# A change to a kernel

A Trainium2 kernel in raw Bass. Each change is traced through the code before it is run; then its result is given, and at the end why.

## The inputs

From the reference program:

~~~python
kernel_name = 'mk_hybrid_d1_jaxref_r4_f06ae2'
~~~

The reference program's inputs, by name, type and shape:

~~~text
L0_attn_a_hidden_states: float32 [2, 1024, 1024]
L0_attn_a_Wq: float32 [1024, 1024]
L0_attn_a_Wk: float32 [256, 1024]
L0_attn_a_Wv: float32 [256, 1024]
L0_attn_a_Wo: float32 [1024, 1024]
L0_attn_b_Wq: float32 [1024, 1024]
L0_attn_b_bq: float32 [1024]
L0_attn_b_Wk: float32 [1024, 1024]
L0_attn_b_bk: float32 [1024]
L0_attn_b_Wv: float32 [1024, 1024]
L0_attn_b_bv: float32 [1024]
L0_attn_b_Wo: float32 [1024, 1024]
L0_attn_b_bo: float32 [1024]
L0_ffn_weight: float32 [1024, 1024]
L0_ffn_lora_A: float32 [8, 1024, 16]
L0_ffn_lora_B: float32 [8, 16, 1024]
L0_ffn_gw1: float32 [32, 1024]
L0_ffn_gb1: float32 [32]
L0_ffn_ln_gamma: float32 [32]
L0_ffn_ln_beta: float32 [32]
L0_ffn_gw2: float32 [8, 32]
L0_ffn_gb2: float32 [8]
~~~

## The kernel

This version passes the check below. Parts that the changes do not touch are left out, as marked.

~~~python
# ... lines 1 to 10 stand in the diff
BATCH, SEQ, DM = 2, 1024, 1024
NH, HD = 32, 32
HG = P // HD
NG = NH // HG
NT = SEQ // P
KT = DM // P
NTOK = BATCH * NT
TOP = 128
E, R = 8, 16
# ... lines 20 to 26 stand in the diff
TR_LN = 2 * NT
TR_UNIT = [HG * -(-(i + 1) // 4) + 1 for i in range(NT)]
TR_GROUP = sum(TR_UNIT)
# ... lines 30 to 35 stand in the diff
        self.sem, self.base, self.n, self.credit = sem, 0, 0, credit
    def at(self, base):
        self.base, self.n = base, 0
    def mark(self, ins):
        ins.then_inc(self.sem, 1)
        self.n += 1
# ... lines 42 to 48 stand in the diff
            return ctx.enter_context(nc.sbuf_tensor(name, shape, dt))
        def sem(name):
            return ctx.enter_context(nc.semaphore(name))
        ident = sb("ident", [P, P])
        ident16 = sb("ident16", [P, P], BF16)
# ... lines 54 to 59 stand in the diff
        PJ = ctx.enter_context(nc.psum_tensor("PJ", [P, 512], F32))
        PV = ctx.enter_context(nc.psum_tensor("PV", [P, 512], F32))
        def carve():
            at = [0]
# ... lines 64 to 80 left out
        WT = take(KT, P)
        NXT = take(3, SEQ)
        SH = take(2, SEQ)
        NXV = take(NT, P)
# ... lines 85 to 103 stand in the diff
        ln_sd = small[:, 144:160]
# ... lines 105 to 110 stand in the diff
                              fx=[sem(f"fx{k}") for k in range(4)], fw=[sem(f"fw{k}") for k in range(4)])
# ... lines 112 to 121 stand in the diff
        def layer(L, topk, src, dst, rope):
            pre = "L0_attn_a_" if L == "A" else "L0_attn_b_"
            return dict(
                s=layer_sems(L), topk=topk, src=src, dst=dst, rope=rope, bias=(L == "B"), gqa=(L == "A"),
                Wq=I[pre + "Wq"], Wk=I[pre + "Wk"], Wv=I[pre + "Wv"], Wo=I[pre + "Wo"],
# ... lines 127 to 130 left out
        A = layer("A", True, x_in, x1, "half")
        B = layer("B", False, x2, x3, "pairs")
        PIECES = [(kind, m, k) for m in range(3) for kind in ("wt", "mm") for k in range(2)] + [("vt", 2, 0), ("vt", 2, 1)]
        assert len(PIECES) == PJ_GROUP
        def apart(eng):
            eng.sem_inc(s0["apart"], 1)
        def att_sync(sp, L):
# ... lines 138 to 143 stand in the diff
                    apart(sp)
                    if L["gqa"] and m:
                        for c in range(HG):
                            sp.dma_start(W_stage[HD * c:HD * c + HD, m, :],
                                         w[bass.ds(g * HD, HD), :]).then_inc(s["w"][m], 16)
                    else:
                        sp.dma_start(W_stage[:, m, :], w[bass.ds(g * P, P), :]).then_inc(s["w"][m], 16)
                    if L["bias"]:
                        bias = L["b"][m].rearrange("(n o) -> n o", o=1)
                        sp.dma_start(bias_st[:, m:m + 1], bias[bass.ds(g * P, P), :]).then_inc(s["w"][m], 16)
            with sp.Fori(0, BATCH) as b:
# ... lines 155 to 158 left out
                if L["bias"]:
                    sp.wait_ge(s["w_free"][0], (b + 1) * NG + 1)
                    apart(sp)
                    sp.dma_start(bo_row, I["L0_attn_b_bo"].rearrange("(a n) -> a n", a=1)).then_inc(s["bo"], 16)
                sp.wait_ge(s["rinv_ready"], (b + 1) * (NG * NT))
                apart(sp)
                for ro in range(KT):
                    if ro >= 4:
                        sp.wait_ge(s["tr_full"], b * TR_BATCH + (TR_LN + NG * TR_GROUP + 2 * (ro - 3)))
                        apart(sp)
                    sp.dma_start(SEL[:, ro % 4, :], L["Wo"][ro * P:ro * P + P, :]).then_inc(s["wo"][ro % 4], 16)
                sp.wait_ge(s["pv_full"], (b + 1) * (NG * NT))
                apart(sp)
                for t in range(NT + 4):
                    if t >= 4:
                        sp.wait_ge(s["o_free"], b * NT + (t - 4) + 1 + 2)
                        apart(sp)
                        sp.dma_start(L["dst"][bass.ds(b * SEQ + (t - 4) * P, P), :],
                                     EX[:, t % 4, :]).then_inc(s["st"][t % 4], 16)
                    if t < NT:
                        if t >= 4:
                            sp.wait_ge(s["st"][t % 4], b * 32 + (s["slot0"] + 16))
                            apart(sp)
                        sp.dma_start(EX[:, t % 4, :], L["src"][bass.ds(b * SEQ + t * P, P), :]).then_inc(s["xo"][t % 4], 16)
                for k in range(4):
                    sp.wait_ge(s["st"][k], b * 32 + (s["slot0"] + 32))
                    apart(sp)
# ... lines 186 to 192 stand in the diff
            def piece(p, kind, m, k):
                pe.wait_ge(s["pj_free"], pj.base + (pj.n + 1))
                if kind == "wt":
                    if k == 0:
                        pe.wait_ge(s["w"][m], (p + 1) * (16 * ((HG if L["gqa"] and m else 1) + (1 if L["bias"] else 0))))
                    for c in range(4):
                        ins = pe.transpose(PJ[:, c * P:c * P + P], W_stage[:, m, (4 * k + c) * P:(4 * k + c + 1) * P],
                                           ident[:, :])
                        if m and k == 0 and c == 0:
                            ins.then_inc(s["w_free"][m - 1], 1)
                    pj.mark(ins)
                elif kind == "mm":
                    for kt in range(KT):
                        ins = pe.matmul(PJ[:, :], WT[:, kt, :], XT[:, kt, k * 512:k * 512 + 512],
                                        start=(kt == 0), stop=(kt == KT - 1))
                    pj.mark(ins)
                else:
                    for c in range(4):
                        t = 4 * k + c
                        ins = pe.transpose(PJ[:, c * P:c * P + P], NXT[:, 2, t * P:t * P + P], ident[:, :])
# ... lines 213 to 221 stand in the diff
                    for c in range(0, n, 512):
                        w = min(512, n - c)
                        last = c + w == n
                        pe.matmul(S_ring[:, x % 2, c:c + w], q, CUR_QK[HD * h:HD * h + HD, 1, c:c + w],
                                  start=True, stop=not last)
                    pe.matmul(S_ring[:, x % 2, n - P:n], ident16[:, :], future16[:, :],
                              start=False, stop=True).then_inc(s["s_full"], 1)
            def attention(it, g, project):
# ... lines 230 to 240 stand in the diff
                        else:
                            pe.wait_ge(s["e_ready"], it * (HG * NT) + (i * HG + h + 1))
                        for c in range(0, i + 1, 4):
                            slot = tr_slot()
                            for kt in range(c, min(c + 4, i + 1)):
                                ins = pe.transpose(slot[:, (kt - c) * P:(kt - c + 1) * P],
                                                   EX[:, h, kt * P:kt * P + P], ident[:, :])
                            tr.mark(ins)
                    pe.wait_ge(s["tr_free"], tr.base + (tr.n + 2))
                    pe.wait_ge(s["pv_free"], it * NT + (i + 1))
                    for h in range(HG):
                        for kt in range(i + 1):
                            ins = pe.matmul(PV[HD * h:HD * h + HD, 0:P], CUR_V[:, kt, HD * h:HD * h + HD],
                                            PT[:, h * NT + kt, :], start=(kt == 0), stop=(kt == i))
                    ins.then_inc(s["pv_full"], 1)
                    slot = tr_slot()
                    pe.wait_ge(s["rinv_ready"], it * NT + (i + 1))
                    tr.mark(pe.matmul(slot[:, 0:P], rinv, ident[:, :],
                                        start=True, stop=True))
            with pe.Fori(0, BATCH) as b:
# ... lines 261 to 281 left out
                WoT = S_sb.rearrange("p a h n -> p (a h) n")
# ... lines 283 to 291 left out
                pe.wait_ge(s["s_free"], (b + 1) * (NG * NT * HG) + 2)
                pe.wait_ge(s["pv_free"], (b + 1) * (NG * NT) + 1)
                if L["bias"]:
                    pe.wait_ge(s["bo"], b * 16 + 16)
                for t in range(NT):
                    pe.wait_ge(s["o_free"], b * NT + (t + 1))
                    for c in range(2):
                        for kt in range(KT):
                            ins = pe.matmul(S_ring[:, t % 2, c * 512:c * 512 + 512], OT[:, kt, t * P:t * P + P],
                                            WoT[:, kt, c * 512:c * 512 + 512], start=(kt == 0),
                                            stop=(kt == KT - 1 and not L["bias"]))
                        if L["bias"]:
# ... lines 304 to 314 stand in the diff
                act.wait_ge(s["tr_full"], tr.base + (tr.n + 1))
                src = TR_ring[:, tr.n % 2, 0:cols]
                if split:
                    src = src.rearrange("p (c n) -> p c n", n=P)
                tr.mark(act.copy(dst, src))
            def piece(kind, m, k):
                act.wait_ge(s["pj_full"], pj.base + (pj.n + 1))
                if kind == "wt":
                    pj.mark(act.copy(WT[:, 4 * k:4 * k + 4, :], PJ[:, :].rearrange("p (c n) -> p c n", n=P)))
                elif kind == "mm":
                    dst = NXT[:, m, k * 512:k * 512 + 512]
                    if L["bias"]:
                        pj.mark(act.activation(dst, PJ[:, :], ACT.Identity, bias=bias_st[:, m:m + 1]))
                    else:
# ... lines 329 to 367 stand in the diff
                act.wait_ge(s["ln_var"], b + 1)
                act.activation(ln_sd[:, 0:NT], ln_ve[:, 0:NT], ACT.Sqrt).then_inc(s["ln_sd"], 1)
                for t in range(NT):
                    for k in range(2):
                        tr_out(XT[:, 4 * k:4 * k + 4, t * P:t * P + P])
# ... lines 373 to 380 left out
                WoT = S_sb.rearrange("p a h n -> p (a h) n")
# ... lines 382 to 385 left out
        def layer_norm(dve, s, chain, n_tiles, b1, load_wait, tile, eps_to_act, write):
# ... lines 387 to 397 left out
            dve.tensor_scalar(ln_ve[:, 0:n_tiles], ln_mv[:, 0:n_tiles, 1], LN_EPS, None, ALU.add).then_inc(s["ln_var"], 1)
# ... lines 399 to 406 left out
            chain.mark(dve.tensor_scalar(tt, tt, -0.5, 1.5, ALU.mult, ALU.add))
            chain.reached(dve)
            chain.mark(dve.tensor_tensor(r, r, tt, ALU.mult))
            chain.reached(dve)
            if write is not None:
# ... lines 412 to 424 stand in the diff
            def finalize(it, g, i):
                dve.wait_ge(s["pv_full"], it * NT + (i + 1))
                dve.wait_ge(s["tr_free"], ch_tr[0] + (sum(TR_UNIT[:i + 1]) + 2))
                dve.tensor_tensor(OT[:, g, i * P:i * P + P], PV[:, 0:P], Rsb, ALU.mult).then_inc(s["pv_free"], 1)
            def shuffle(p1, m):
                dve.wait_ge(s["pj_free"], p1 * PJ_GROUP + (4 * m + 4 + 1))
# ... lines 431 to 436 stand in the diff
                dve.wait_ge(s["pj_free"], it * PJ_GROUP + (PJ_GROUP + 1))
# ... lines 438 to 484 stand in the diff
                def norm(t):
                    dve.tensor_scalar(XL[:, t, :], XL[:, t, :], ln_mv[:, t, 0:1], ln_r[:, t:t + 1], ALU.subtract,
                                      ALU.mult).then_inc(s["x_norm"], 1)
                layer_norm(dve, s, ch, NT, b + 1, lambda t: dve.wait_ge(s["xl"][t], b * 16 + (s["xl0"] + 16)), lambda t: XL[:, t, :],
                           None, norm)
                assert ch.n == CH_LN, ch.n
                for m in range(2):
                    shuffle(b * NG, m)
# ... lines 493 to 499 stand in the diff
                    dve.wait_ge(s["o_full"], b * NT + (t + 1))
# ... lines 501 to 520 stand in the diff
        FW = take(KT, NCOL)
        F_stage = take(4, DM)
        F_gw1 = take(DM)
# ... lines 524 to 548 left out
        def ffn_layer(n, src, dst):
            s = dict(**{q: sem(f"F{n}_{q}") for q in (
# ... lines 551 to 559 left out
        def ffn_sync(sp, F):
# ... lines 561 to 564 left out
            for ro in range(KT):
                if ro >= 4:
                    sp.wait_ge(s["tr_full"], 2 * (ro - 3))
                sp.dma_start(F_stage[:, ro % 4, :], I[FPRE + "weight"][ro * P:ro * P + P, :]).then_inc(s["wl"][ro % 4], 16)
            sp.dma_start(F_gw1[0:HID, :], I[FPRE + "gw1"]).then_inc(s["gw1"], 16)
            for e in range(E):
                for kt in range(KT):
                    sp.dma_start(FW[:, kt, DM + HID + e * R:DM + HID + e * R + R],
                                 I[FPRE + "lora_A"][e, kt * P:kt * P + P, :]).then_inc(s["loraA"], 16)
            sp.dma_start(F_B, I[FPRE + "lora_B"].rearrange("e r o -> (e r) o")).then_inc(s["misc"], 16)
            for k, nme in enumerate(("gb1", "ln_gamma", "ln_beta", "gb2")):
                w = HID if k < 3 else E
                sp.dma_start(F_row[:, k, 0:w], I[FPRE + nme].partition_broadcast(P)).then_inc(s["misc"], 16)
            sp.dma_start(F_gw2T[0:HID, :], I[FPRE + "gw2"].rearrange("e f -> f e"),
                         allow_slow_non_contiguous=True).then_inc(s["misc"], 16)
            for t in range(NTOK):
                sp.wait_ge(s["l_done"], t + 1)
                sp.dma_start(F["dst"][t * P:t * P + P, :], FX[:, t, :]).then_inc(s["st"], 16)
# ... lines 583 to 666 left out
        def ffn_scalar(act, F):
            s = F["s"]
            tr = Tally(s["tr_free"])
            act.sem_inc(s["tr_free"], 2)
            act.sem_inc(s["a_free"], 2)
            def tr_out(dst, cols=512, parts=P, n=P):
                act.wait_ge(s["tr_full"], tr.base + (tr.n + 1))
                tr.mark(act.copy(dst, TR_ring[0:parts, tr.n % 2, 0:cols].rearrange("p (c n) -> p c n", n=n)))
# ... lines 675 to 681 left out
            with act.Fori(0, NTOK // 2) as tp:
                tr.at(tp * 4 + T_W)
                for q in range(2):
# ... lines 685 to 690 left out
                    act.copy(F_h[:, tp * 2 + q, :], aux[:, 0:HID]).then_inc(s["h_in"], 1)
                    act.copy(F_tmp[:, tp * 2 + q, :], aux[:, HID:HID + E * R]).then_inc(s["a_free"], 1)
# ... lines 693 to 701 left out
            act.activation(F_p[:, :, 1], F_p[:, :, 0], ACT.Exp).then_inc(s["exp_out"], 1)
            for c in range(4):
                tr_out2(F_tT[:, 4 * c:4 * c + 4, :])
        def ffn_vector(dve, F):
            s = F["s"]
            ch = Tally(s["chain"])
            dve.sem_inc(s["m_free"], 2)
            def step(ins):
                ch.mark(ins)
                ch.reached(dve)
# ... lines 712 to 720 left out
            dve.tensor_scalar(f_ve, f_mv[:, :, 1], LN_EPS, None, ALU.add).then_inc(s["ln_var"], 1)
# ... lines 722 to 729 left out
            def norm(t, q):
                dve.tensor_scalar(F_xn[:, q, :], FX[:, t, :], f_mv[:, bass.ds(t, 1), 0], f_r[:, bass.ds(t, 1)],
                                  ALU.subtract, ALU.mult).then_inc(s["x_norm"], 1)
# ... lines 733 to 735 left out
            for tp in range(NTOK // 2):
                for q in range(2):
# ... lines 738 to 741 left out
                    dve.tensor_tensor(FX[:, t, :], FX[:, t, :], S_ring[:, q, :], ALU.add).then_inc(s["m_free"], 1)
# ... lines 743 to 754 left out
            dve.tensor_scalar(F_va, F_va, 1.0 / HID, LN_EPS, ALU.mult, ALU.add).then_inc(s["h_ln"], 1)
# ... lines 756 to 774 left out
            dve.tensor_tensor(F_p[:, :, 0], F_top[:, :, 1], F_top[:, :, 0], ALU.subtract).then_inc(s["exp_in"], 1)
            dve.drain().then_inc(s["oh"], 1)
# ... lines 777 to 788 left out
            tmp = F_tmp.rearrange("p t (e r) -> p (t e) r", r=R)
            w = F_w.rearrange("p t e -> p (t e)").unsqueeze(2).to_broadcast([P, NTOK * E, R])
            dve.wait_ge(s["a_free"], NTOK + 2)
            dve.tensor_tensor(tmp, tmp, w, ALU.mult).then_inc(s["t_ready"], 1)
            for t in range(NTOK):
                dve.wait_ge(s["l_full"], t + 1)
                dve.tensor_tensor(FX[:, t, :], FX[:, t, :], S_ring[:, t % 2, :], ALU.add).then_inc(s["l_done"], 1)
        block = ctx.enter_context(nc.Block())
        @block.sync
        def _(sp):
            sp.dma_start(ident[:, :], ident_d).then_inc(s0["const"], 16)
            sp.dma_start(ones[:, :], future_d).then_inc(s0["const"], 16)
            sp.dma_start(iota[:, :], iota_d).then_inc(s0["const"], 16)
            att_sync(sp, A)
            ffn_sync(sp, F1)
            att_sync(sp, B)
            ffn_sync(sp, F2)
# ... lines 806 to 818 stand in the diff
            ffn_scalar(act, F2)
        @block.vector
        def _(dve):
            dve.wait_ge(s0["const"], 48)
# ... lines 823 to 835 stand in the diff
        "L0_attn_b_Wq", "L0_attn_b_bq", "L0_attn_b_Wk", "L0_attn_b_bk", "L0_attn_b_Wv", "L0_attn_b_bv",
        "L0_attn_b_Wo", "L0_attn_b_bo", "L0_ffn_weight", "L0_ffn_lora_A", "L0_ffn_lora_B", "L0_ffn_gw1",
        "L0_ffn_gb1", "L0_ffn_ln_gamma", "L0_ffn_ln_beta", "L0_ffn_gw2", "L0_ffn_gb2"]
def tables():
# ... lines 840 to 844 left out
    half, pairs = d % (HD // 2), d // 2
    sign_half = np.where(d < HD // 2, -1.0, 1.0).astype(np.float32)
    sign_pairs = np.where(d % 2 == 0, -1.0, 1.0).astype(np.float32)
    c = np.stack([np.tile(cos[half], (HG, 1)), np.tile(cos[pairs], (HG, 1))])
# ... lines 849 to 859 stand in the diff
    import concourse.bacc as _bacc
    from concourse import mybir as _mybir
    from concourse.bass_utils import run_bass_kernel_spmd as _run
# ... lines 863 to 877 left out
~~~

## The check

Each version is built for the chip and then run in the instruction-level simulator with its race detector on. The run must end, and the outputs must be finite and agree with the reference within bounds. A version can fail by a data race, a semaphore race, a deadlock, NaN or inf, wrong values, a read of memory that it has not written, or a refusal by the build. The simulator fills memory that was never written with NaN and refuses most reads of bytes that still belong to an earlier tile.

## Change 1, to the kernel above

~~~diff
--- before.py
+++ after.py
@@ -1,10 +1,12 @@
 from contextlib import ExitStack
+from statistics import NormalDist
 import numpy as np
 import concourse.bass as bass
 from concourse import mybir
 F32 = mybir.dt.float32
 BF16 = mybir.dt.bfloat16
 U32 = mybir.dt.uint32
+I32 = mybir.dt.int32
 ALU = mybir.AluOpType
 ACT = mybir.ActivationFunctionType
 P = 128
@@ -20,7 +22,7 @@
 HID = 4 * E
 CAPACITY = int(3.0 * BATCH * SEQ / E)
 LN_EPS = 1e-5
-QK_SCALE = 2.0 ** -30
+QK_SCALE = 2.0 ** -20
 EXP_SCALE = (1.0 / (QK_SCALE * QK_SCALE)) / float(np.sqrt(np.float32(HD)))
 FUTURE = -0.25
 TAKEN = -1.0
@@ -30,6 +32,12 @@
 TR_WO = 2 * KT
 TR_BATCH = TR_LN + NG * TR_GROUP + TR_WO
 PJ_GROUP = 14
+NC = 5
+CMIN = TOP - 7
+AIM = (CMIN + TOP) / 2.0
+STEP_OVER = 2.0
+ACT_HEADS = (2, 3)
+UNIT_PIECES = [(0, 1, 2), (3, 4, 5), (6,), (7, 8, 9), (10,), (11,), (12, 13), ()]
 QK_ROPE = {"half": [(d + 16) % 32 for d in range(32)], "pairs": [d ^ 1 for d in range(32)]}
 class Tally:
     def __init__(self, sem, credit=0):
@@ -42,7 +50,7 @@
         return self.n
     def reached(self, eng, n=None):
         eng.wait_ge(self.sem, self.base + ((self.n if n is None else n) + self.credit))
-def build(nc, I, rope_cos, rope_sin, ident_d, future_d, iota_d, x1, x2, x3, out):
+def build(nc, I, rope_cos, rope_sin, ident_d, future_d, iota_d, search_d, x1, x2, x3, out):
     ctx = ExitStack()
     with ctx:
         def sb(name, shape, dt=F32):
@@ -54,6 +62,8 @@
         future16 = sb("future16", [P, P], BF16)
         ones = sb("ones", [P, P])
         iota = sb("iota", [P, E])
+        halves = sb("halves", [P, HG])
+        half, one_half = halves[:, 0:1], halves[:, :]
         arena = sb("arena", [P, 52736])
         S_ring = ctx.enter_context(nc.psum_tensor("S_ring", [P, 2, 1024], F32))
         TR_ring = ctx.enter_context(nc.psum_tensor("TR_ring", [P, 2, 512], F32))
@@ -85,19 +95,34 @@
         CUR_QK = take(2, SEQ)
         CUR_V = take(NT, P)
         S_sb = take(2, HG, SEQ)
-        WoT = arena[:, 0:0]
         SEL = take(HG, SEQ)
         EX = take(HG, SEQ)
         PT = take(HG * NT, P)
         COS = take(SEQ)
         SIN = take(SEQ)
         small = take(512)
-        m8 = small[:, 0:32].rearrange("p (h e) -> p h e", h=HG)
-        m8b = small[:, 32:64].rearrange("p (h e) -> p h e", h=HG)
-        nb = small[:, 64:68]
-        sums = small[:, 68:72]
-        rinv = small[:, 384:512]
+        G = small[:, 0:40].rearrange("p (h e) -> p h e", h=HG)
+        points = small[:, 40:64].rearrange("p (s h e) -> p s h e", s=3, h=HG)
+        tstar = small[:, 64:68]
+        sums = small[:, 68:76].rearrange("p (s h) -> p s h", s=2)
         bias_st = small[:, 76:79]
+        ended_well = small[:, 79:80].bitcast(I32)
+        anchor = small[:, 80:88].rearrange("p (h e) -> p h e", h=HG)
+        mv = small[:, 88:96].rearrange("p (h e) -> p h e", h=HG)
+        sd = small[:, 96:100]
+        slope = small[:, 100:104]
+        act_sum = small[:, 104:106]
+        tmp = small[:, 108:128].rearrange("p (k h) -> p k h", h=HG)
+        mx = small[:, 128:136].rearrange("p (s h) -> p s h", s=2)
+        nb = small[:, 136:144].rearrange("p (s h) -> p s h", s=2)
+        OH = small[:, 144:176].rearrange("p (h j) -> p h j", h=HG)
+        m8 = OH
+        PR = small[:, 176:208].rearrange("p (h j) -> p h j", h=HG)
+        tnext = small[:, 208:212]
+        good = small[:, 212:216]
+        st6 = small[:, 216:240].rearrange("p (h e) -> p h e", h=HG)
+        z_tab = small[:, 240:248]
+        slope_tab = small[:, 248:256]
         ln_st = small[:, 80:92].rearrange("p (a b) -> p a b", a=2)
         ln_mv = small[:, 96:128].rearrange("p (t c) -> p t c", c=2)
         ln_ve = small[:, 128:144]
@@ -105,6 +130,7 @@
         ln_r = small[:, 160:176]
         ln_t = small[:, 176:192]
         Rsb = small[:, 256:384]
+        rinv = small[:, 384:512]
         s0 = dict(const=sem("const"), ones=sem("ones"), apart=sem("apart"))
         dma = dict(xl=[sem(f"xl{t}") for t in range(NT)], wo=[sem(f"wo{k}") for k in range(4)],
                               xo=[sem(f"xo{k}") for k in range(4)], st=[sem(f"st{k}") for k in range(4)],
@@ -112,10 +138,12 @@
         def layer_sems(L):
             s = dict(**{n: sem(f"{L}_{n}") for n in (
                       "tab", "x_norm", "ln_var", "ln_sd", "tr_full", "tr_free", "pj_full", "pj_free", "s_full",
-                      "s_free", "s_copied", "e_ready", "p_ready", "nb_ready", "rinv_ready", "pv_full", "pv_free",
+                      "s_free", "e_ready", "p_ready", "nb_ready", "rinv_ready", "pv_full", "pv_free",
                       "handoff", "shuffled", "roped", "o_full", "o_free", "chain", "bo")})
             s["xl"], s["wo"], s["xo"], s["st"] = dma["xl"], dma["wo"], dma["xo"], dma["st"]
             s["xl0"], s["slot0"] = (0, 0) if L == "A" else (BATCH * 16, BATCH * 32)
+            if L == "A":
+                s.update({n: sem(f"{L}_{n}") for n in ("stats", "sd", "t_new", "counted", "below", "good", "flag")})
             s["w"] = [sem(f"{L}_w{m}") for m in range(3)]
             s["w_free"] = [sem(f"{L}_wfree{m}") for m in range(3)]
             return s
@@ -138,6 +166,8 @@
             s = L["s"]
             sp.dma_start(COS, L["cos"]).then_inc(s["tab"], 16)
             sp.dma_start(SIN, L["sin"]).then_inc(s["tab"], 16)
+            if L["topk"]:
+                sp.dma_start(small[:, 240:256], search_d).then_inc(s["tab"], 16)
             def weights(p, g):
                 for m, w in enumerate((L["Wq"], L["Wk"], L["Wv"])):
                     sp.wait_ge(s["w_free"][m], p + 1)
@@ -186,7 +216,6 @@
         def att_tensor(pe, L):
             s = L["s"]
             tr, pj = Tally(s["tr_full"]), Tally(s["pj_full"])
-            first = [True]
             def tr_slot():
                 pe.wait_ge(s["tr_free"], tr.base + (tr.n + 1))
                 return TR_ring[:, tr.n % 2, :]
@@ -213,9 +242,9 @@
                         if t == 0:
                             ins.then_inc(s["w_free"][2], 1)
                     pj.mark(ins)
-            def scores(it, i):
+            def scores(it, i, heads=range(HG)):
                 n = (i + 1) * P
-                for h in range(HG):
+                for h in heads:
                     x = i * HG + h
                     pe.wait_ge(s["s_free"], it * (NT * HG) + (x + 1))
                     q = CUR_QK[HD * h:HD * h + HD, 0, i * P:i * P + P]
@@ -230,11 +259,19 @@
                 pe.wait_ge(s["handoff"], it * 3 + 3)
                 scores(it, 0)
                 for i in range(NT):
-                    if i + 1 < NT:
+                    searched = L["topk"] and i > 0
+                    if i + 1 < NT and not searched:
                         scores(it, i + 1)
-                        if project:
-                            for j in (2 * i, 2 * i + 1):
-                                piece(it + 1, *PIECES[j])
+                    if project:
+                        for j in UNIT_PIECES[i]:
+                            piece(it + 1, *PIECES[j])
+                    if searched:
+                        if i + 1 < NT:
+                            scores(it, i + 1, (0, 1))
+                        pe.wait_ge(s["good"], it * (NT - 1) + i)
+                        pe.matmul(PV[0:1, 504:504 + HG], ones[:, 0:1], good, start=True, stop=True).then_inc(s["flag"], 1)
+                        if i + 1 < NT:
+                            scores(it, i + 1, (2, 3))
                     for h in range(HG):
                         if L["topk"] and i:
                             pe.wait_ge(s["p_ready"], it * (HG * (NT - 1)) + ((i - 1) * HG + h + 1))
@@ -304,11 +341,9 @@
                             ins = pe.matmul(S_ring[:, t % 2, c * 512:c * 512 + 512], ones[0:1, :],
                                             bo_row[0:1, c * 512:c * 512 + 512], start=False, stop=True)
                     ins.then_inc(s["o_full"], 1)
-                assert True
         def att_scalar(act, L):
             s = L["s"]
             tr, pj = Tally(s["tr_free"]), Tally(s["pj_free"])
-            act.sem_inc(s["s_free"], 2)
             act.sem_inc(s["tr_free"], 2)
             act.sem_inc(s["pj_free"], 1)
             def tr_out(dst, cols=512, split=4):
@@ -329,39 +364,61 @@
                         pj.mark(act.copy(dst, PJ[:, :]))
                 else:
                     pj.mark(act.copy(NXV[:, 4 * k:4 * k + 4, :], PJ[:, :].rearrange("p (c n) -> p c n", n=P)))
-            def scores_out(it, i):
-                if i >= 2:
-                    act.wait_ge(s["rinv_ready"], it * NT + (i - 1))
+            def exps(it, i):
                 n = (i + 1) * P
+                act.wait_ge(s["nb_ready"], it * NT + (i + 1))
+                act.wait_ge(s["s_free"], it * (NT * HG) + (i * HG + HG + 2))
                 for h in range(HG):
-                    x = i * HG + h
-                    act.wait_ge(s["s_full"], it * (NT * HG) + (x + 1))
-                    act.copy(S_sb[:, i % 2, h, 0:n], S_ring[:, x % 2, 0:n]).then_inc(s["s_free"], 1)
+                    if L["topk"] and i:
+                        ins = act.activation(EX[:, h, 0:n], S_sb[:, i % 2, h, 0:n], ACT.Exp,
+                                             bias=nb[:, i % 2, h:h + 1], scale=EXP_SCALE)
+                    else:
+                        ins = act.activation(EX[:, h, 0:n], S_sb[:, i % 2, h, 0:n], ACT.Exp,
+                                             bias=nb[:, i % 2, h:h + 1], scale=EXP_SCALE,
+                                             accum_out=sums[:, i % 2, h:h + 1])
+                    ins.then_inc(s["e_ready"], 1)
+            def probs_out(i, heads):
+                for h in heads:
+                    for c in range(0, i + 1, 4):
+                        w = min(4, i + 1 - c)
+                        tr_out(PT[:, h * NT + c:h * NT + c + w, :], cols=w * P)
+            def count(it, i, k):
+                n = (i + 1) * P
+                act.wait_ge(s["t_new"], it * ((NT - 1) * NC) + ((i - 1) * NC + k + 1))
+                for h in ACT_HEADS:
+                    act.activation(SEL[:, h, 0:n], S_sb[:, i % 2, h, 0:n], ACT.Sign, bias=points[:, k % 3, h, 1:2],
+                                   scale=-1.0, accum_out=act_sum[:, h - 2:h - 1]).then_inc(s["counted"], 1)
             def attention(it, project):
-                act.wait_ge(s["handoff"], it * 3 + 3)
-                scores_out(it, 0)
                 for i in range(NT):
                     n = (i + 1) * P
-                    if i + 1 < NT:
-                        scores_out(it, i + 1)
-                        if project:
-                            for j in (2 * i, 2 * i + 1):
-                                piece(*PIECES[j])
-                    act.wait_ge(s["nb_ready"], it * NT + (i + 1))
-                    act.wait_ge(s["s_free"], it * (NT * HG) + (i * HG + HG + 2))
-                    for h in range(HG):
-                        if L["topk"] and i:
-                            ins = act.activation(EX[:, h, 0:n], S_sb[:, i % 2, h, 0:n], ACT.Exp,
-                                                 bias=nb[:, h:h + 1], scale=EXP_SCALE)
-                        else:
-                            ins = act.activation(EX[:, h, 0:n], S_sb[:, i % 2, h, 0:n], ACT.Exp,
-                                                 bias=nb[:, h:h + 1], scale=EXP_SCALE, accum_out=sums[:, h:h + 1])
-                        ins.then_inc(s["e_ready"], 1)
-                    for h in range(HG):
-                        for c in range(0, i + 1, 4):
-                            w = min(4, i + 1 - c)
-                            tr_out(PT[:, h * NT + c:h * NT + c + w, :], cols=w * P)
-                    tr_out(Rsb, cols=P, split=0)
+                    pieces = [PIECES[j] for j in UNIT_PIECES[i]] if project else []
+                    if L["topk"] and i:
+                        count(it, i, 0)
+                        probs_out(i - 1, (0, 1))
+                        count(it, i, 1)
+                        probs_out(i - 1, (2, 3))
+                        count(it, i, 2)
+                        count(it, i, 3)
+                        tr_out(Rsb, cols=P, split=0)
+                        count(it, i, 4)
+                        for q in pieces[:-1]:
+                            piece(*q)
+                        act.wait_ge(s["below"], it * ((NT - 1) * 2) + i * 2)
+                        for h in ACT_HEADS:
+                            act.activation(EX[:, h, 0:n], SEL[:, h, 0:n], ACT.Sign, bias=half,
+                                           accum_out=act_sum[:, h - 2:h - 1]).then_inc(s["counted"], 1)
+                        exps(it, i)
+                        for q in pieces[-1:]:
+                            piece(*q)
+                    else:
+                        if i:
+                            probs_out(i - 1, range(HG))
+                            tr_out(Rsb, cols=P, split=0)
+                        exps(it, i)
+                        for q in pieces:
+                            piece(*q)
+                probs_out(NT - 1, range(HG))
+                tr_out(Rsb, cols=P, split=0)
             with act.Fori(0, BATCH) as b:
                 tr.at(b * TR_BATCH)
                 pj.at(b * (PJ_GROUP * NG))
@@ -412,13 +469,14 @@
                 for t in range(n_tiles):
                     write(t)
         CH_LN = 3 * NT + 5
-        CH_GROUP = {True: (NT - 1) * (HG * 32 + 1) + 1 * HG + 1, False: NT * HG + 1}
+        CH_UNIT = 74
         def att_vector(dve, L):
             s = L["s"]
             ch = Tally(s["chain"])
-            per_group = {True: (NT - 1) * HG * 32 + HG, False: NT * HG}[L["topk"]]
+            per_group = {True: (NT - 1) * CH_UNIT, False: 0}[L["topk"]]
             per_batch = CH_LN + NG * per_group
             dve.sem_inc(s["pv_free"], 1)
+            dve.sem_inc(s["s_free"], 2)
             dve.sem_inc(s["o_free"], 2)
             for m in range(3):
                 dve.sem_inc(s["w_free"][m], 1)
@@ -431,6 +489,119 @@
                 apart(dve)
                 dve.stream_shuffle(SH[:, m, :], NXT[:, m, :], QK_ROPE[L["rope"]]).then_inc(s["shuffled"], 1)
             ch_tr = [0]
+            def step(ins):
+                ch.mark(ins)
+                ch.reached(dve)
+            def scores_out(it, i):
+                n = (i + 1) * P
+                for h in range(HG):
+                    x = i * HG + h
+                    dve.wait_ge(s["s_full"], it * (NT * HG) + (x + 1))
+                    dve.tensor_scalar(S_sb[:, i % 2, h, 0:n], S_ring[:, x % 2, 0:n], 1.0, -1.0, ALU.mult, ALU.max,
+                                      accum_out=mx[:, i % 2, h:h + 1]).then_inc(s["s_free"], 1)
+                dve.wait_ge(s["s_free"], it * (NT * HG) + (i * HG + HG + 2))
+                dve.tensor_scalar(nb[:, i % 2, :], mx[:, i % 2, :], -EXP_SCALE, None, ALU.mult).then_inc(s["nb_ready"], 1)
+            def statistics(it, i):
+                every = max(1, i // 2)
+                for h in range(HG):
+                    ch.mark(dve.bn_stats(st6[:, h, :], S_sb[:, i % 2, h, 0:i * P:every]))
+                ch.reached(dve)
+                apart(dve)
+                for h in range(HG):
+                    ins = dve.bn_aggr(mv[:, h, :], st6[:, h, :])
+                    if h + 1 < HG:
+                        ch.mark(ins)
+                    else:
+                        ins.then_inc(s["stats"], 1)
+            def first_threshold(it, i):
+                dve.wait_ge(s["sd"], it * (NT - 1) + i)
+                ch.mark(dve.tensor_scalar(slope, sd, slope_tab[:, i:i + 1], None, ALU.mult))
+                dve.scalar_tensor_tensor(out=points[:, 0, :, 1], in0=sd, scalar=z_tab[:, i:i + 1], in1=mv[:, :, 0],
+                                         op0=ALU.mult, op1=ALU.add).then_inc(s["t_new"], 1)
+            def search_step(it, i, k):
+                n = (i + 1) * P
+                N, Q = points[:, k % 3], points[:, (k - 1) % 3]
+                t_next = points[:, (k + 1) % 3, :, 1]
+                e, t = N[:, :, 0], N[:, :, 1]
+                dve.wait_ge(s["t_new"], it * ((NT - 1) * NC) + ((i - 1) * NC + k + 1))
+                for h in range(HG):
+                    if h not in ACT_HEADS:
+                        ch.mark(dve.tensor_scalar(SEL[:, h, 0:n], S_sb[:, i % 2, h, 0:n], N[:, h, 1:2], -AIM,
+                                                  ALU.is_ge, ALU.add, accum_out=N[:, h, 0:1]))
+                signs_to_counts(it, i, k, N[:, 2:4, 0])
+                if k == 0:
+                    step(dve.tensor_scalar(tmp[:, 0, :], e, 0.0, 2 * STEP_OVER, ALU.is_ge, ALU.mult))
+                    step(dve.tensor_scalar(tmp[:, 0, :], tmp[:, 0, :], -STEP_OVER, None, ALU.add))
+                    step(dve.tensor_tensor(tmp[:, 0, :], tmp[:, 0, :], e, ALU.add))
+                    step(dve.tensor_tensor(tmp[:, 0, :], tmp[:, 0, :], slope, ALU.mult))
+                    dve.tensor_tensor(t_next, t, tmp[:, 0, :], ALU.add).then_inc(s["t_new"], 1)
+                    dve.tensor_copy(anchor, N)
+                    dve.tensor_copy(G[:, :, 0:2], N)
+                else:
+                    if k >= 2 and k + 1 < NC:
+                        step(dve.tensor_tensor(tmp[:, 0, :], e, Q[:, :, 0], ALU.mult))
+                        step(dve.tensor_scalar(tmp[:, 1, :], tmp[:, 0, :], 0.0, None, ALU.is_lt))
+                        apart(dve)
+                        step(dve.copy_predicated(anchor, tmp[:, 1, :].bitcast(I32).unsqueeze(2).to_broadcast([P, HG, 2]), Q))
+                    if k + 1 < NC:
+                        ch.mark(dve.tensor_tensor(tmp[:, 1, :], anchor[:, :, 0], e, ALU.subtract))
+                        step(dve.tensor_tensor(tmp[:, 0, :], anchor[:, :, 1], t, ALU.subtract))
+                        step(dve.tensor_scalar(tmp[:, 1, :], tmp[:, 1, :], 0.1, None, ALU.add))
+                        ch.mark(dve.reciprocal(tmp[:, 2, :], tmp[:, 1, :]))
+                        step(dve.tensor_tensor(tmp[:, 0, :], tmp[:, 0, :], e, ALU.mult))
+                        step(dve.tensor_tensor(tmp[:, 0, :], tmp[:, 0, :], tmp[:, 2, :], ALU.mult))
+                        dve.tensor_tensor(t_next, t, tmp[:, 0, :], ALU.subtract).then_inc(s["t_new"], 1)
+                    step(dve.tensor_tensor(tmp[:, 3, :], e, e, ALU.mult))
+                    step(dve.tensor_scalar(tmp[:, 4, :], tmp[:, 3, :], (TOP - AIM) ** 2 + 0.5, None, ALU.is_le))
+                    apart(dve)
+                    dve.copy_predicated(G[:, :, 0:2], tmp[:, 4, :].bitcast(I32).unsqueeze(2).to_broadcast([P, HG, 2]), N)
+            def signs_to_counts(it, i, k, out):
+                dve.wait_ge(s["counted"], it * ((NT - 1) * 2 * (NC + 1)) + ((i - 1) * 2 * (NC + 1) + 2 * k + 2))
+                step(dve.tensor_scalar(out, act_sum, -0.5, (i + 1) * P / 2 - AIM, ALU.mult, ALU.add))
+            def settle(it, i):
+                n = (i + 1) * P
+                below = [None] * HG
+                for h in (2, 3, 0, 1):
+                    ins = dve.scalar_tensor_tensor(out=SEL[:, h, 0:n], in0=S_sb[:, i % 2, h, 0:n], scalar=G[:, h, 1:2],
+                                                   in1=S_sb[:, i % 2, h, 0:n], op0=ALU.is_ge, op1=ALU.subtract, reverse1=True)
+                    if h in ACT_HEADS:
+                        ins.then_inc(s["below"], 1)
+                    else:
+                        ch.mark(ins)
+                dve.wait_ge(s["below"], it * ((NT - 1) * 2) + i * 2)
+                ch.reached(dve)
+                apart(dve)
+                for h in (2, 3, 0, 1):
+                    ch.mark(dve.max(G[:, h, 2:10], SEL[:, h, 0:n]))
+                signs_to_counts(it, i, NC, G[:, 2:4, 0])
+                step(dve.tensor_scalar(tmp[:, 0, :], G[:, :, 0], -1.0, TOP - AIM, ALU.mult, ALU.add))
+                step(dve.tensor_tensor(OH, tmp[:, 0, :].unsqueeze(2).to_broadcast([P, HG, 8]),
+                                       iota[:, :].unsqueeze(1).to_broadcast([P, HG, 8]), ALU.is_equal))
+                for dst, at in ((tstar, 1), (tnext, 2)):
+                    step(dve.tensor_tensor(PR, OH, G[:, :, at:at + 8], ALU.mult))
+                    step(dve.tensor_reduce(dst, PR, mybir.AxisListType.X, ALU.add))
+                dve.tensor_tensor(good, tstar, tnext, ALU.is_gt).then_inc(s["good"], 1)
+            def repair(it, i):
+                n = (i + 1) * P
+                dve.wait_ge(s["flag"], it * (NT - 1) + i)
+                step(dve.tensor_reduce(small[0:1, 106:107], PV[0:1, 504:504 + HG], mybir.AxisListType.X, ALU.add))
+                step(dve.tensor_copy(ended_well[0:1, :], small[0:1, 106:107]))
+                apart(dve)
+                rows = dve.value_load(ended_well[0:1, :])
+                with dve.If(rows != HG * P):
+                    for h in range(HG):
+                        dve.max(m8[:, h, :], S_sb[:, i % 2, h, 0:n])
+                        dve.drain()
+                        dve.match_replace(SEL[:, h, 0:n], m8[:, h, :], S_sb[:, i % 2, h, 0:n], TAKEN)
+                        dve.drain()
+                        with dve.Fori(0, TOP // 8 - 1):
+                            dve.max(m8[:, h, :], SEL[:, h, 0:n])
+                            dve.drain()
+                            dve.match_replace(SEL[:, h, 0:n], m8[:, h, :], SEL[:, h, 0:n], TAKEN)
+                            dve.drain()
+                        dve.tensor_scalar(S_sb[:, i % 2, h, 0:n], SEL[:, h, 0:n], TAKEN / 2, None, ALU.is_le)
+                    dve.memset(tstar, 0.5)
+                    dve.drain()
             def attention(it, b, g, project):
                 ch_tr[0] = b * TR_BATCH + TR_LN + g * TR_GROUP
                 dve.wait_ge(s["roped"], it * 2 + 2)
@@ -438,47 +609,39 @@
                 for m in range(2):
                     dve.tensor_tensor(CUR_QK[:, m, :], NXT[:, m, :], SH[:, m, :], ALU.add).then_inc(s["handoff"], 1)
                 dve.tensor_copy(CUR_V, NXV).then_inc(s["handoff"], 1)
+                scores_out(it, 0)
                 for i in range(NT):
                     n = (i + 1) * P
-                    sel = L["topk"] and i > 0
-                    last = [0] * HG
-                    if ch.n:
-                        ch.reached(dve)
-                    for h in range(HG):
-                        dve.wait_ge(s["s_free"], it * (NT * HG) + (i * HG + h + 1 + 2))
+                    searched = L["topk"] and i > 0
+                    if searched:
+                        for k in range(NC):
+                            search_step(it, i, k)
+                        finalize(it, g, i - 1)
+                        if project and i in (2, 4):
+                            shuffle(it + 1, i // 2 - 1)
+                        settle(it, i)
+                    if i + 1 < NT:
+                        scores_out(it, i + 1)
+                        if L["topk"]:
+                            statistics(it, i + 1)
+                    if i and not searched:
+                        finalize(it, g, i - 1)
+                        if project and i in (2, 4):
+                            shuffle(it + 1, i // 2 - 1)
+                    dve.wait_ge(s["e_ready"], it * (HG * NT) + (i * HG + HG))
+                    if searched:
                         apart(dve)
-                        last[h] = ch.mark(dve.max(m8[:, h, :], S_sb[:, i % 2, h, 0:n]))
-                    if sel:
-                        for r in range(TOP // 8):
-                            for h in range(HG):
-                                top = m8[:, h, :] if r == 0 else m8b[:, h, :]
-                                ch.reached(dve, last[h])
-                                apart(dve)
-                                last[h] = ch.mark(dve.match_replace(
-                                    SEL[:, h, 0:n], top, S_sb[:, i % 2, h, 0:n] if r == 0 else SEL[:, h, 0:n], TAKEN))
-                            if r + 1 < TOP // 8:
-                                for h in range(HG):
-                                    ch.reached(dve, last[h])
-                                    apart(dve)
-                                    last[h] = ch.mark(dve.max(m8b[:, h, :], SEL[:, h, 0:n]))
-                    ch.reached(dve)
-                    dve.tensor_scalar(nb[:, :], m8[:, :, 0], -EXP_SCALE, None, ALU.mult).then_inc(s["nb_ready"], 1)
-                    if i:
-                        finalize(it, g, i - 1)
-                    if project and i == 2:
-                        shuffle(it + 1, 0)
-                    if project and i == 4:
-                        shuffle(it + 1, 1)
-                    for h in range(HG) if sel else (HG - 1,):
-                        dve.wait_ge(s["e_ready"], it * (HG * NT) + (i * HG + h + 1))
-                        if sel:
-                            dve.scalar_tensor_tensor(out=EX[:, h, 0:n], in0=SEL[:, h, 0:n], scalar=TAKEN / 2,
-                                                     in1=EX[:, h, 0:n], op0=ALU.is_le, op1=ALU.mult,
-                                                     accum_out=sums[:, h:h + 1]).then_inc(s["p_ready"], 1)
-                    if sel:
+                        repair(it, i)
+                    if L["topk"] and i + 1 < NT:
+                        first_threshold(it, i + 1)
+                    if searched:
+                        for h in range(HG):
+                            dve.scalar_tensor_tensor(out=EX[:, h, 0:n], in0=S_sb[:, i % 2, h, 0:n], scalar=tstar[:, h:h + 1],
+                                                     in1=EX[:, h, 0:n], op0=ALU.is_ge, op1=ALU.mult,
+                                                     accum_out=sums[:, i % 2, h:h + 1]).then_inc(s["p_ready"], 1)
                         dve.wait_ge(s["p_ready"], it * (HG * (NT - 1)) + i * HG)
                     dve.reciprocal(rinv.rearrange("p (h d) -> p h d", h=HG),
-                                   sums.unsqueeze(2).to_broadcast([P, HG, HD])).then_inc(s["rinv_ready"], 1)
+                                   sums[:, i % 2, :].unsqueeze(2).to_broadcast([P, HG, HD])).then_inc(s["rinv_ready"], 1)
                 finalize(it, g, NT - 1)
             with dve.Fori(0, BATCH) as b:
                 ch.at(b * per_batch)
@@ -493,7 +656,7 @@
                 with dve.Fori(0, NG - 1) as g:
                     ch.at(b * per_batch + CH_LN + g * per_group)
                     attention(b * NG + g, b, g, True)
-                    assert ch.n == per_group_real(L, ch.n, per_group), (ch.n, per_group)
+                    assert ch.n == per_group, (ch.n, per_group)
                 ch.at(b * per_batch + CH_LN + (NG - 1) * per_group)
                 attention(b * NG + NG - 1, b, NG - 1, False)
                 for t in range(NT):
@@ -501,20 +664,26 @@
                     dve.wait_ge(s["xo"][t % 4], b * 32 + (s["slot0"] + 16 + 16 * (t // 4)))
                     dve.tensor_tensor(EX[:, t % 4, :], EX[:, t % 4, :], S_ring[:, t % 2, :],
                                       ALU.add).then_inc(s["o_free"], 1)
-        def per_group_real(L, n, want):
-            assert n == want, (n, want)
-            return want
         def att_pool(pool, L):
             s = L["s"]
-            def rope(p1):
+            def rope(p1, m):
+                pool.wait_ge(s["shuffled"], p1 * 2 + (m + 1))
+                pool.tensor_tensor(SH[:, m, :], SH[:, m, :], SIN, ALU.mult)
+                pool.tensor_tensor(NXT[:, m, :], NXT[:, m, :], COS, ALU.mult).then_inc(s["roped"], 1)
+            def attention(it, project):
+                for i in range(1, NT):
+                    if project and i in (3, 5):
+                        rope(it + 1, i // 2 - 1)
+                    if L["topk"]:
+                        pool.wait_ge(s["stats"], it * (NT - 1) + i)
+                        pool.tensor_tensor(sd, mv[:, :, 1], one_half, ALU.pow).then_inc(s["sd"], 1)
+            pool.wait_ge(s["tab"], 48 if L["topk"] else 32)
+            with pool.Fori(0, BATCH) as b:
                 for m in range(2):
-                    pool.wait_ge(s["shuffled"], p1 * 2 + (m + 1))
-                    pool.tensor_tensor(SH[:, m, :], SH[:, m, :], SIN, ALU.mult)
-                    pool.tensor_tensor(NXT[:, m, :], NXT[:, m, :], COS, ALU.mult).then_inc(s["roped"], 1)
-            pool.wait_ge(s["tab"], 32)
-            with pool.Fori(0, BATCH) as b:
-                with pool.Fori(0, NG) as g:
-                    rope(b * NG + g)
+                    rope(b * NG, m)
+                with pool.Fori(0, NG - 1) as g:
+                    attention(b * NG + g, True)
+                attention(b * NG + NG - 1, False)
         take = carve()
         FX = take(NTOK, DM)
         NCOL = DM + HID + E * R
@@ -806,13 +975,14 @@
         @block.tensor
         def _(pe):
             pe.wait_ge(s0["const"], 48)
-            pe.wait_ge(s0["ones"], 3)
+            pe.wait_ge(s0["ones"], 4)
             att_tensor(pe, A)
             ffn_tensor(pe, F1)
             att_tensor(pe, B)
             ffn_tensor(pe, F2)
         @block.scalar
         def _(act):
+            act.wait_ge(s0["ones"], 4)
             att_scalar(act, A)
             ffn_scalar(act, F1)
             att_scalar(act, B)
@@ -823,13 +993,16 @@
             dve.tensor_copy(ident16[:, :], ident[:, :]).then_inc(s0["ones"], 1)
             dve.tensor_copy(future16[:, :], ones[:, :]).then_inc(s0["ones"], 1)
             dve.wait_ge(s0["ones"], 2)
+            dve.memset(halves[:, :], 0.5).then_inc(s0["ones"], 1)
             dve.memset(ones[:, :], 1.0).then_inc(s0["ones"], 1)
+            dve.wait_ge(A["s"]["tab"], 48)
             att_vector(dve, A)
             ffn_vector(dve, F1)
             att_vector(dve, B)
             ffn_vector(dve, F2)
         @block.gpsimd
         def _(pool):
+            pool.wait_ge(s0["ones"], 4)
             att_pool(pool, A)
             att_pool(pool, B)
 _INS = ["L0_attn_a_hidden_states", "L0_attn_a_Wq", "L0_attn_a_Wk", "L0_attn_a_Wv", "L0_attn_a_Wo",
@@ -849,11 +1022,16 @@
     s = np.stack([np.tile(sin[half] * sign_half[:, None], (HG, 1)), np.tile(sin[pairs] * sign_pairs[:, None], (HG, 1))])
     k = np.float32(QK_SCALE)
     future = np.where(np.arange(P)[None, :] > np.arange(P)[:, None], FUTURE, 0.0)
+    normal = NormalDist()
+    keys = np.maximum(np.arange(NT)[None, :] * P + np.arange(P)[:, None] + 1, P + 1)
+    z = np.vectorize(lambda n: normal.inv_cdf(1.0 - AIM / n))(keys)
+    slope = 1.0 / (keys * np.exp(-z * z / 2) / np.sqrt(2 * np.pi))
     return {
         "rope_cos": (c * k).astype(np.float32), "rope_sin": (s * k).astype(np.float32),
         "ident": np.eye(P, dtype=np.float32),
         "future": future.astype(np.float32),
         "expert_ids": np.tile(np.arange(E, dtype=np.float32), (P, 1)),
+        "search": np.concatenate([z, slope], axis=1).astype(np.float32),
     }
 def kernel(**inputs):
     import numpy as _np
~~~

### Trace

1. Hunks in order.
- Imports and constants: adds `NC`, `AIM`, `ACT_HEADS`, `UNIT_PIECES`; `QK_SCALE` becomes 2^-20.
- `build`: adds `search_d` and `halves`.
- `small`: re-carved into `G`, `points`, `mv`, `sd`, `tmp`, `mx`, `nb`, `OH`, `PR`, `good`, `st6` and the tables at 240:256.
- Semaphores: drops `s_copied`; layer A gains seven.
- Sync: one more `tab` DMA, so A reaches 48.
- PE: scores split by head, pieces rescheduled, flag matmul into `PV[0:1, 504:508]`.
- ACT: no longer copies scores; does sign counts and late `probs_out`.
- DVE: score copy, statistics, search, settle, repair.
- Pool: per-head rope and the square root.
- Start-up: `ones` reaches 4. `tables` gains `search`.

2. Does the build assertion `ch.n == per_group` hold with `CH_UNIT = 74`? Marks per unit:
- k=0: 2 heads, 1 in `signs_to_counts`, 4 steps: 7.
- k=1: 3 + 6 + 2 = 11.
- k=2 and k=3: 3, then 3 steps for the anchor (the `copy_predicated` is stepped), 6, 2: 14 each.
- k=4: 3 + 2 = 5. The search sums to 51.
- `settle`: 2 + 4 + 1 + 2 + 4 = 13.
- `statistics`: 4 + 3 = 7. `repair`: 2. `first_threshold`: 1.
51 + 13 + 7 + 2 + 1 = 74, and each part runs seven times, so 518 = 7*74. Layer B marks nothing and expects 0.

3. Overlaps in `small`. `points` is 40:64 (3*4*2 = 24), `sums` 68:76, bias 76:79, `ended_well` 79, `anchor` 80:88, `mv` 88:96, `sd` 96:100, `slope` 100:104, `act_sum` 104:106, column 106 for the flag sum, `tmp` 108:128, `mx` 128:136, `nb` 136:144. These are disjoint. The layer-norm views overlay 80:192. Could batch 1's normalisation hit a live reader? Pool's read of `mv` is behind the `sd` wait, ACT's read of `nb` is behind `e_ready`, and `act_sum` is behind `counted`. The tables at 240:256 lie outside the normalisation views.

4. Semaphore totals. `t_new` gets 1 from `first_threshold` and 4 from k=0..3, hence `NC` = 5 per unit; the first wait is for 1 and the last in a group for 35. `counted` gets 2*5 + 2 = 12; unit 1, k=0 waits 2, k=4 waits 10, settle waits 12, and unit 7's settle waits 84. `below` gets 2 per unit. `good`, `flag`, `stats` and `sd` get 1. Each has one incrementing engine, so no foreign increment can meet a wait.

5. Search buffers. ACT `count(k)` reads `points[:, k % 3]`; DVE writes slot `(k+1) % 3` only after waiting for both counts of k, so the reader of that slot, k-2, is done. `act_sum` is rewritten by count k+1 only after `t_new`, behind the step that consumed it. `SEL` heads 2 and 3 are written by settle after k=4's counts, and by the next unit's count only after `first_threshold`, itself after `max` and repair.

6. Does the piece schedule deadlock? Unit 0: DVE copies scores 0 and 1, ACT does `exps(0)`, then frees pieces 0, 1, 2. Unit 1: PE issues 3 and stops at 4 until ACT frees 3, which follows count 4. Counts need DVE steps and unit 0's transposes, which PE has already issued. ACT then frees 3 and 4, PE issues 5 and scores heads 0 and 1, and waits on `good`; that needs `below` and the final signs, neither of which needs PE. The flag matmul and heads 2 and 3 follow. Unit 2's piece 6 waits on piece 5, freed after `exps(1)`. Middle unit 3 handles 7, 8, 9 likewise; unit 7 has none. `shuffle` at i=2 needs pieces 0..3 and at i=4 needs 0..7: both are freed in earlier units.

7. Pool at i=3 ropes m=0 before the square root for unit 3. DVE shuffles in unit 2 before `statistics(3)`, so `first_threshold(3)` can be met. i=5 repeats this with unit 4.

8. PV bank. The flag matmul waits on `good(i)`, behind `finalize(i-1)` in the DVE FIFO. Repair's PSUM read waits on `flag`; PE's next PV matmuls wait on `p_ready(i)`, behind repair. The Trainium skill's PSUM page says a `first_mm` clear covers bank times quadrant; no PV group is open then.

9. Removed waits. ACT lost `handoff`; does piece 2's copy race with `CUR_QK`'s read of `NXT`? ACT waits on `nb_ready`, behind `s_full`, and PE's scores waited for `handoff` at 3. The removed `rinv_ready` wait protected `S_sb`; DVE now rewrites that slot after `e_ready` and `p_ready` of the slot's prior unit. The Wo copy into `S_sb` follows `probs_out(NT - 1)`, whose transposes waited on `p_ready`.

10. Same-engine reads. k=4 ends with an unmarked `copy_predicated(G[:, :, 0:2], ...)`; settle then reads `scalar=G[:, h, 1:2]` with no chain wait between. `finalize` waits only on `pv_full` and `tr_free`, which do not cover it. Is that stale? The skill's VectorE page measures the stale pointer scalar between consecutive operations and says one intervening DVE operation removes it. Here `finalize`'s `tensor_tensor` into `OT` always intervenes. On that measure the value has landed; a detector accepting only semaphores would object. This is the weakest place. ACT's Sign into `EX[:, 2:4]` followed by `exps` over the same bytes is write after write on a strict FIFO queue.

11. Values. Key counts run from 129, so `inv_cdf(1 - 124.5/129)` is finite. The reciprocal sees integers or halves plus 0.1, never zero. Settle turns taken entries to about -1, `max` gives the eight below, and 128 - count picks index 0..7; out of range gives `tstar = tnext = 0`, so `good` is 0 and repair runs. Repair removes 8 + 15*8 = 128. The squared spread at 2^-40 scaling stays normal fp32. The sampled row at i=7 has 299 elements. The search relies on scalar 2 seeding the accumulator once (-AIM, and -1.0 for max); the printed forms are consistent with that, but the skill does not say.

12. Start-up: `ones` gets 2, then 2 after the wait on 2; consumers wait for 4. DVE waits `tab` 48 before the tables. The call passing `search_d` is in left-out lines.

13. No count, order or deadlock fault was established. The riskiest access is settle's read of `G` after k=4, closed only by `finalize`'s intervening `dve.tensor_tensor(OT...)`. If the detector rejects that, the failure would be a data race in the first searched unit. The forecast is a pass, with that reservation.

Verdict before the run: it passes the check (chance of passing: 62 in 100).

### Result

The version failed with a data race.

~~~text
RaceCondition: Single-core race (core 0)
READ(arena) without proper synchronization with prior op WRITE(arena) which is DVE instruction #129, but this READ is only synchronized with DVE instructions through #128.
Prior Instruction I-8834 : DVE CopyPredicated out=[dt.float32@arena_set+52224:[[52736, 128], [10, 4], [1, 2]]] in=[dt.int32@arena_set+52348:[[52736, 128], [1, 4], [0, 2]], dt.float32@arena_set+52272:[[52736, 128], [1, 8]]] 
Current Instruction I-8860 : DVE TensorScalarPtr out=[dt.float32@arena_set+39936:[[52736, 128], [1, 256]]] in=[dt.float32@arena_set+35840:[[52736, 128], [1, 256]], dt.float32@arena_set+52245:[[52736, 128], [1, 1]], dt.float32@arena_set+35840:[[52736, 128], [1, 256]]] op0=AluOpType.is_ge reverse0=False op1=AluOpType.subtract reverse1=True apply_transpose=False is_tensor_scalar_addr=False is_scalar_tensor_tensor=True is_tensor_tensor_scan=False negate_second_output=False  update:S[A_below]++1
~~~

## Trying a fix

Step 10 found this: DVE #129 is k=4's unmarked `copy_predicated(G[:, :, 0:2], ...)`; settle's read at arena 52245, `G[:, 2, 1:2]`, is covered only through #128. An intervening `finalize` supplies no wait. The ACT Sign/`exps` overlap on `EX`, likewise unwaited, gets one too.

~~~diff
--- before.py
+++ after.py
@@ -408,4 +408,5 @@
                             act.activation(EX[:, h, 0:n], SEL[:, h, 0:n], ACT.Sign, bias=half,
                                            accum_out=act_sum[:, h - 2:h - 1]).then_inc(s["counted"], 1)
+                        act.wait_ge(s["counted"], it * ((NT - 1) * 2 * (NC + 1)) + i * 2 * (NC + 1))
                         exps(it, i)
                         for q in pieces[-1:]:
@@ -470,5 +471,5 @@
                     write(t)
         CH_LN = 3 * NT + 5
-        CH_UNIT = 74
+        CH_UNIT = 75
         def att_vector(dve, L):
             s = L["s"]
@@ -555,5 +556,7 @@
                     step(dve.tensor_scalar(tmp[:, 4, :], tmp[:, 3, :], (TOP - AIM) ** 2 + 0.5, None, ALU.is_le))
                     apart(dve)
-                    dve.copy_predicated(G[:, :, 0:2], tmp[:, 4, :].bitcast(I32).unsqueeze(2).to_broadcast([P, HG, 2]), N)
+                    ins = dve.copy_predicated(G[:, :, 0:2], tmp[:, 4, :].bitcast(I32).unsqueeze(2).to_broadcast([P, HG, 2]), N)
+                    if k + 1 == NC:
+                        step(ins)
             def signs_to_counts(it, i, k, out):
                 dve.wait_ge(s["counted"], it * ((NT - 1) * 2 * (NC + 1)) + ((i - 1) * 2 * (NC + 1) + 2 * k + 2))
~~~

The last predicated copy now increments `chain` and DVE waits for it before settle. Earlier copies are covered by later steps. One more mark makes 75 per unit, 525 per group, matching `CH_UNIT`. ACT waits for 12*i in `counted`, which its own two final signs complete, so no cycle arises. The risk left is a later hidden race or wrong values in search or repair. Chance of passing: 77 in 100.

The patched version passed the check.

The run confirms that waiting on the last copy's own increment ends the reported race, and that 75 marks per unit balance; the patched version was not run on a chip. The patch cures the reported race. `finalize` does wait, on `pv_full` and `tr_free`, but neither covers the copy. The `counted` wait before `exps` was not tested alone, so its need is not proven.

## Why change 1 failed

The deciding rule, from the message, is that a same-engine read on the Vector engine needs a wait or an explicit drain covering its writer; queue order does not count. Before the change the selection chain kept it: each `match_replace` and each later `max` stood behind `ch.reached(dve, last[h])`, which waited for the marked operation that it depended on.

On a chip this pair is likely harmless. The VectorE page measured a stale pointer scalar only between consecutive operations, and one intervening DVE operation removed it; here `finalize`'s `tensor_tensor` intervenes. The exact pair is not run on a chip.

The trace in hindsight. Step 10 found the exact pair and said a detector accepting only semaphores would object; step 13 even placed it in the first searched unit. The error was in the weighing: the chip measurement about one intervening operation was allowed to close a question put to a race detector. The printed code showed the stricter rule. `step` pairs every mark with `ch.reached(dve)`, and `settle` itself waits before `dve.max` reads `SEL`.

Step 10 also closed the ACT rewrite of `EX[:, 2:4]` with strict FIFO order, which is not a wait for the Sign to complete. The patched version waits on `counted` before `exps`, so it no longer has that unordered rewrite. Whether the checker would have rejected it is not run.

The recount of step 2 holds: 51 + 13 + 7 + 2 + 1 = 74. The values in steps 4 and 5 hold as well. Step 1 calls Pool's rope per head, which is wrong: `rope(p1, m)` handles one of the Q and K tiles per call, for all four heads of the group at once. The slip played no part in the failure.

To carry over. When a change adds a chain of dependent operations on the Vector engine, check that each writer carries an increment, or is followed by a compute operation that does, and that a wait reaches it before the read, or that an explicit drain stands between the two. An intervening operation may protect the chip but does not satisfy this race detector.
